# A change to a kernel

A Trainium2 kernel in raw Bass. Each change is traced through the code before it is run; then its result is given, and at the end why.

## The inputs

From the reference program:

~~~python
kernel_name = 'mk_cond_resid_d1_seqx_r2_73e926'
_drawn_inputs = setup_inputs
def setup_inputs(seed: int=0):
    np.random.seed(seed)
    _w = jnp.asarray
    def _rec_inputs():
        import jax
        import jax.numpy as jnp
        _rk = jax.random.key(seed)
        x = 0.0001044 + 1 * jax.random.normal(jax.random.fold_in(_rk, 1), (16, 512, 512), jnp.float32)
        _lenS = 512 - jax.random.randint(jax.random.fold_in(_rk, 7), (16,), 0, max(1, 512 // 4) + 1, jnp.int32)
        _lenS2 = 512 - jax.random.randint(jax.random.fold_in(_rk, 8), (16,), 0, max(1, 512 // 4) + 1, jnp.int32)
        cond_1024 = 0.00141218 + 0.997886 * jax.random.normal(jax.random.fold_in(_rk, 11), (16, 512), jnp.float32)
        return (x, cond_1024)
    x, cond_1024 = _rec_inputs()
    def _L0_cond_setup():
        import jax, jax.numpy as jnp
        import numpy as np
        B, T, C = (64, 256, 512)
        key = jax.random.key(seed)
        ks = jax.random.split(key, 17)
        s_in = 1.0 / np.sqrt(C)
        def lin(kw, kb, fan_in):
            s = 1.0 / np.sqrt(fan_in)
            W = jax.random.uniform(kw, (C, fan_in), jnp.float32, -s, s)
            b = jax.random.uniform(kb, (C,), jnp.float32, -s, s)
            return (W, b)
        Wxz, bxz = lin(ks[0], ks[1], C)
        Whz, bhz = lin(ks[2], ks[3], C)
        Wxr, bxr = lin(ks[4], ks[5], C)
        Whr, bhr = lin(ks[6], ks[7], C)
        Wxh, bxh = lin(ks[8], ks[9], C)
        Whh, bhh = lin(ks[10], ks[11], C)
        Whq, bhq = lin(ks[12], ks[13], C)
        X = jax.random.normal(ks[14], (B, T, C), jnp.float32)
        h0 = jax.random.normal(ks[15], (B, C), jnp.float32)
        return {'X': X, 'h0': h0, 'Wxz': Wxz, 'bxz': bxz, 'Whz': Whz, 'bhz': bhz, 'Wxr': Wxr, 'bxr': bxr, 'Whr': Whr, 'bhr': bhr, 'Wxh': Wxh, 'bxh': bxh, 'Whh': Whh, 'bhh': bhh, 'Whq': Whq, 'bhq': bhq}
    _L0_cond_all = _L0_cond_setup()
    _L0_cond_in = {k: v for k, v in _L0_cond_all.items() if k in ('Wxz', 'bxz', 'Whz', 'bhz', 'Wxr', 'bxr', 'Whr', 'bhr', 'Wxh', 'bxh', 'Whh', 'bhh', 'Whq', 'bhq')}
    del _L0_cond_all
    return {'x': x, 'cond_1024': cond_1024, 'L0_cond_Wxz': _L0_cond_in['Wxz'], 'L0_cond_bxz': _L0_cond_in['bxz'], 'L0_cond_Whz': _L0_cond_in['Whz'], 'L0_cond_bhz': _L0_cond_in['bhz'], 'L0_cond_Wxr': _L0_cond_in['Wxr'], 'L0_cond_bxr': _L0_cond_in['bxr'], 'L0_cond_Whr': _L0_cond_in['Whr'], 'L0_cond_bhr': _L0_cond_in['bhr'], 'L0_cond_Wxh': _L0_cond_in['Wxh'], 'L0_cond_bxh': _L0_cond_in['bxh'], 'L0_cond_Whh': _L0_cond_in['Whh'], 'L0_cond_bhh': _L0_cond_in['bhh'], 'L0_cond_Whq': _L0_cond_in['Whq'], 'L0_cond_bhq': _L0_cond_in['bhq']}
def setup_inputs(seed=0):
    import zlib
    import numpy as np
    out = dict(_drawn_inputs(seed))
    spreads = {}
    factors = {'cond_1024': 3.353,
     'L0_cond_bxz': 22.801,
     'L0_cond_Whz': 4.098,
     'L0_cond_bhz': 24.378,
     'L0_cond_Wxr': 8.0,
     'L0_cond_bxr': 200.0,
     'L0_cond_Whr': 8.0,
     'L0_cond_bhr': 200.0,
     'L0_cond_bxh': 4.701,
     'L0_cond_bhh': 4.614}
    for name, (base, spread) in spreads.items():
        noise = np.random.default_rng([zlib.crc32(name.encode()), seed]).standard_normal(out[name].shape)
        drawn = base * np.exp(spread * noise) if base else spread * noise
        out[name] = jnp.asarray(drawn.astype(out[name].dtype))
    for name, factor in factors.items():
        out[name] = (out[name] * factor).astype(out[name].dtype)
    return out
~~~

## The kernel

This version passes the check below. Parts that the changes do not touch are left out, as marked.

~~~python
from contextlib import ExitStack
import concourse.bass as bass
from concourse import mybir
F32 = mybir.dt.float32
ALU = mybir.AluOpType
ACT = mybir.ActivationFunctionType
PE = mybir.EngineType.PE
P = 128
G = 4
Q = 32
B = 16
C = G * P
R, Z, H = range(3)
PARTS = [(0, 1), (1, 2), (2, 4)]
N = len(PARTS)
BLOCK = 96
HALF = 2 * BLOCK
COLS = 2 * HALF
X_OF = {1: 4, 2: 5, 3: 3, 4: 6, 5: 0, 6: 1, 7: 2}
W_OF = {1: 4, 2: 5, 3: 6, 4: 3, 5: 0, 6: 1, 7: 2}
X_RAW = {(0, 0): 0, (0, 1): 1, (1, 1): 2, (1, 0): 3}
W_RAW = {(0, 0): 0, (1, 0): 1, (1, 1): 2, (0, 1): 3}
FIRST, SECOND = (1, 2, 4), (5, 6, 7, 3)
PLACE = {b: n for n, b in enumerate(FIRST + SECOND)}
V0, V1, U1, T1, T2, T3, T4 = 4, 5, 6, 0, 1, 2, 3
def gru(nc, x_t, x_res, h0, w_x, w_h, w_q, b_gate, b_out, out):
    turns = x_t.shape[0]
    pairs = 4 * turns
    half = G // 2
    YW = P // 2
    with ExitStack() as ctx:
        def sb(name, shape):
            return ctx.enter_context(nc.sbuf_tensor(name, shape, F32))
        def bank(name):
            return ctx.enter_context(nc.psum_tensor(name, [P, 512], F32))
        def sem(name):
            return ctx.enter_context(nc.semaphore(name))
        w_all = sb("w_all", [P, 8, 2 * G * HALF])
# ... lines 39 to 43 left out
        bias_rows = sb("bias_rows", [P, COLS])
# ... lines 45 to 65 left out
        scanned = sb("scanned", [P, 2, G, 3 * B, 2])
        states = scanned[:, :, :, :, 1]
        h0_in = sb("h0_in", [P, G, B])
        zeros = sb("zeros", [P, 512])
# ... lines 70 to 74 left out
        r_gate = sb("r_gate", [P, G, B])
        z_gate = sb("z_gate", [P, G, B])
        u_bank = [bank("u_bank0"), bank("u_bank1")]
        v_bank = bank("v_bank")
        y_bank = bank("y_bank")
        a_bank = bank("a_bank")
        b_bank = bank("b_bank")
        c_bank = bank("c_bank")
        d_bank = bank("d_bank")
        zeros_ready = sem("zeros_ready")
        zeroed = sem("zeroed")
        sums_zeroed = sem("sums_zeroed")
        wx_loaded = [sem("wv_loaded"), sem("wu_loaded")]
        wh_loaded = [sem(f"wh_loaded{g}") for g in range(3)]
        wq_loaded = sem("wq_loaded")
        bias_out_loaded = sem("bias_out_loaded")
        t_ready = {T1: sem("t1_ready"), T2: sem("t2_ready"), T3: sem("t3_ready"), T4: sem("t4_ready")}
        w_sub_made = sem("w_sub_made")
        w_sub3_made = sem("w_sub3_made")
        bias_loaded = sem("bias_loaded")
        biases_in = sem("biases_in")
        bias_ready = sem("bias_ready")
        start_ready = sem("start_ready")
        h0_loaded = sem("h0_loaded")
        h0_ready = sem("h0_ready")
        ones_ready = sem("ones_ready")
# ... lines 101 to 156 left out
        RH = 2 * P
        def flat(t):
            return t.rearrange("p m b -> p (m b)")
        def gate_rows(g, par, rows):
            if g == Z:
                return v_bank[rows, P * par:P * (par + 1)]
            at = 0 if g == R else P
            return u_bank[par][rows, at:at + P]
        def gate_part(g, par, a, b):
            if g == Z:
                return v_bank[:, P * par + Q * a:P * par + Q * b]
            at = 0 if g == R else P
            return u_bank[par][:, at + Q * a:at + Q * b]
        def state_before(c):
            par, s = divmod(c, 2)
            return states[:, 1 - par, :, 2 * B:3 * B] if s == 0 else states[:, par, :, B:2 * B]
        def w_block(slot, j, l):
            return w_all[:, slot].rearrange("p (j t l c) -> p j t l c", j=2, t=G, l=2)[:, j, :, l, :]
        def w_summed(n, slot):
            return w_sub[:, n - 1, slot].rearrange("p (t c) -> p t c", t=G)
        def turn_loop(eng, turn):
            turn(0)
            turn(1)
            with eng.Fori(2, turns - 2) as n:
                turn(n)
            turn(turns - 2, begins=False)
            turn(turns - 1, ends=False, begins=False)
        @block.sync
        def _(sp):
            def load_x(k):
                sp.dma_start(x_all[:, 4:8], x_t[k + 2]).then_inc(x_loaded, 16)
            def load_res(k, par):
                sp.dma_start(y_io[:, par], x_res[k]).then_inc(y_loaded[par], 16)
            def store(k, par):
                sp.wait_ge(y_added, k + 1)
                sp.dma_start(out[k], y_io[:, par]).then_inc(stored[par], 16)
            def turn(n, ends=True, begins=True):
                first = isinstance(n, int) and n == 0
                for odd in range(2):
                    i = 2 * n + odd
                    if odd == 0 and begins and not first:
                        sp.wait_ge(x_sub_made, 4 * n)
                        sp.wait_ge(p4a_done, n)
                        load_x(n)
                    if not first:
                        for par in range(2):
                            sp.wait_ge(stored[par], 16 * (i - 1))
                            load_res(2 * i - 2 + par, par)
                    if not first or odd == 1:
                        for par in range(2):
                            store(2 * i - 2 + par, par)
            sp.dma_start(x_plain[:, 0, 0:2], x_t[0][:, 0:2]).then_inc(x_first_loaded, 16)
            sp.dma_start(w_all[:, 4:6], w_x[:, 0:2]).then_inc(wx_loaded[0], 16)
            sp.dma_start(h0_in[:], h0).then_inc(h0_loaded, 16)
            sp.dma_start(w_all[:, 6:8], w_x[:, 2:4]).then_inc(wx_loaded[1], 16)
            sp.dma_start(x_plain[:, 0, 2:4], x_t[0][:, 2:4]).then_inc(x_second_loaded, 16)
            for g in range(3):
                sp.dma_start(wh[g][:], w_h[g]).then_inc(wh_loaded[g], 16)
            sp.dma_start(x_plain[:, 1], x_t[1]).then_inc(x_rest_loaded, 16)
            load_x(0)
            sp.wait_ge(wh_loaded[Z], 16)
            sp.dma_start(wq[:], w_q).then_inc(wq_loaded, 16)
            sp.dma_start(bias_out[:], b_out).then_inc(bias_out_loaded, 16)
            load_res(0, 0)
            load_res(1, 1)
            for par in range(2):
                sp.dma_start(y_last[:, par], x_res[pairs - 2 + par]).then_inc(y_last_loaded[par], 16)
            turn_loop(sp, turn)
            for par in range(2):
                sp.wait_ge(y_added, pairs - 1 + par)
                sp.dma_start(out[pairs - 2 + par], y_last[:, par]).then_inc(stored[par], 16)
            for par in range(2):
                sp.wait_ge(stored[par], 32 * turns)
        @block.gpsimd
        def _(pool):
            def output_biases():
                pool.wait_ge(bias_out_loaded, 16)
                nc.gpsimd.tensor_copy(bias_q[:, 0:YW], bias_out[:, 0:YW])
                nc.gpsimd.tensor_tensor(bias_q[:, YW:2 * YW], bias_out[:, YW:P], bias_out[:, 0:YW], ALU.subtract)
                nc.gpsimd.memset(bias_q[:, 2 * YW:3 * YW], 0.0).then_inc(bias_q_ready, 1)
# ... lines 237 to 268 left out
            def combine(op, made, z, x, k):
                pool.wait_ge(made, 7 * k + op - 1) if op > 1 or not isinstance(k, int) or k > 0 else None
                of = {1: (x(0, 0), z(1), z(2)), 2: (z(6), z(1), z(6)), 3: (z(3), z(5), z(3)),
                      4: (x(0, 1), z(6), z(3)), 5: (z(7), z(6), z(7)), 6: (x(1, 0), z(7), z(4)),
                      7: (x(1, 1), z(7), z(5))}[op]
                nc.gpsimd.tensor_tensor(*of, ALU.add).then_inc(made, 1)
            def part(i, l, row=None, cols=None):
                at = HALF * cols + BLOCK * l
                if row is None:
                    return x_parts[:].rearrange("p (a i) c -> p a i c", a=2)[:, :, i, at:at + BLOCK]
                return x_parts[:, 2 * row + i, at:at + BLOCK]
# ... lines 280 to 309 left out
            def wait_put(put, count):
                pool.wait_ge(put, count)
            def after_state(t):
                pool.wait_ge(state_ready[N - 1], t + 1)
            def after_sums(i):
                pool.wait_ge(ys4_ready, i + 1)
            def after_reset(t):
                pool.wait_ge(reset_ready[N - 1], t + 1)
            def after_kept(t):
                pool.wait_ge(kept_ready, t + 1)
            def w_t3(m):
                at = slice(m * G * BLOCK, (m + 1) * G * BLOCK)
                nc.gpsimd.tensor_tensor(w_all[:, T3, at], w_all[:, U1, at], w_all[:, 7, at], ALU.subtract
                                        ).then_inc(t_ready[T3], 1)
            def w_sub3(slot):
                if slot in t_ready:
                    pool.wait_ge(t_ready[slot], 4 if slot == T3 else 2 if slot == T4 else 1)
                nc.gpsimd.tensor_tensor(w_summed(3, slot), w_block(slot, 1, 1), w_block(slot, 0, 1), ALU.subtract
                                        ).then_inc(w_sub3_made, 1)
            def start_values():
                pool.wait_ge(bias_ready, 1)
                b1v, b2v, b1u, b2u = (bias_rows[:, BLOCK * m:BLOCK * (m + 1)] for m in range(4))
                to = [start_of[:, m, 0:BLOCK] for m in range(4)]
                nc.gpsimd.tensor_copy(to[0], b1v)
                nc.gpsimd.tensor_tensor(to[1], b2v, b1v, ALU.subtract).then_inc(start_ready, 1)
                nc.gpsimd.tensor_tensor(to[2], b1u, b1v, ALU.subtract)
                nc.gpsimd.tensor_tensor(bias_diff[:], b2u, b1u, ALU.subtract).then_inc(start_ready, 1)
                pool.wait_ge(start_ready, 2)
                nc.gpsimd.tensor_tensor(to[3], bias_diff[:], to[1], ALU.subtract).then_inc(start_ready, 1)
            def turn(n, ends=True, begins=True):
                static = isinstance(n, int)
                first, second = static and n == 0, static and n == 1
# ... lines 342 to 428 left out
                if ends:
# ... lines 430 to 432 left out
                    combine_21(3, n - 1)
            nc.gpsimd.memset(zeros[:], 0.0).then_inc(zeros_ready, 1)
            nc.gpsimd.memset(ones[:], 1.0).then_inc(ones_ready, 1)
            nc.gpsimd.memset(scanned[:], 0.0).then_inc(zeroed, 1)
            nc.gpsimd.memset(scan_by[:], 0.0).then_inc(zeroed, 1)
            nc.gpsimd.memset(reset_state[:], 0.0).then_inc(zeroed, 1)
            nc.gpsimd.memset(h_sums[:], 0.0).then_inc(sums_zeroed, 1)
            nc.gpsimd.memset(wq_sums[:], 0.0).then_inc(sums_zeroed, 1)
            nc.gpsimd.memset(start_of[:], 0.0).then_inc(zeroed, 1)
            pool.wait_ge(zeroed, 4)
            pool.wait_ge(h0_loaded, 16)
            nc.gpsimd.tensor_copy(states[:, 1, :, 2 * B:3 * B], h0_in[:]).then_inc(h0_ready, 1)
            start_values()
            pool.wait_ge(wx_loaded[0], 16)
            pool.wait_ge(wx_loaded[1], 16)
            w_t3(0)
            w_t3(1)
            turn_loop(pool, turn)
        @block.tensor
        def _(pe):
            def x_products(to, a, blocks, only=None):
                x, w = X_OF[a], W_OF[a]
                x_raw = x_all[:, x].rearrange("p (i j q) -> p i j q", i=2, j=2)
                for at, b in enumerate(blocks):
                    if only is not None and at not in only:
                        continue
                    of = {1: x_raw[:, 0, 0], 2: x_raw[:, 0, 1], 4: x_raw[:, 1, 1], 3: x_sub[:, 3, x],
                          5: x_sub[:, 0, x], 6: x_sub[:, 1, x], 7: x_sub[:, 2, x]}[b]
                    by = {1: lambda: w_block(w, 0, 0), 2: lambda: w_block(w, 1, 0), 3: lambda: w_block(w, 1, 1),
                          4: lambda: w_summed(4, w), 5: lambda: w_summed(1, w), 6: lambda: w_summed(2, w),
                          7: lambda: w_summed(3, w)}[b]()
                    for j in range(G):
                        mm = nc.tensor.matmul(to[Q * j:Q * (j + 1), BLOCK * at:BLOCK * (at + 1)], of, by[:, j, :],
                                              start=False, stop=True, skip_group_check=True)
                return mm
            def plain(q, to, cols, width):
                n, p = divmod(q, 4)
                row, i = divmod(p, 2)
                for m in range(G):
                    k, j = divmod(m, 2)
                    x = x_plain[:, n, X_RAW[row, k]].rearrange("p (i j q) -> p i j q", i=2, j=2)[:, i, j]
                    w = [w_all[:, 4 + W_RAW[k, l]].rearrange("p (j t c) -> p j t c", j=2, t=G)[:, j] for l in range(2)]
                    for t in range(G):
                        rows = slice(Q * t, Q * (t + 1))
                        for l in range(2):
                            lo, hi = max(cols, HALF * l), min(cols + width, HALF * (l + 1))
                            if lo < hi:
                                mm = nc.tensor.matmul(to(rows, lo, hi), x, w[l][:, t, lo - HALF * l:hi - HALF * l],
                                                      start=False, stop=(m == G - 1), skip_group_check=True)
                return mm
            def plain_to_gates(q):
                par = q % 2
                plain(q, lambda rows, lo, hi: u_bank[par][rows, lo:hi], 0, RH)
                plain(q, lambda rows, lo, hi: v_bank[rows, P * par + lo - RH:P * par + hi - RH], RH, P)
            def plain_to(q, to):
                plain(q, lambda rows, lo, hi: to[rows, lo:hi], 0, COLS).then_inc(plain_done, 1)
            def y_product(at, of, w):
                for m in range(half):
                    for j in range(G):
                        mm = nc.tensor.matmul(y_bank[Q * j:Q * (j + 1), at:at + YW], of(m), w(m, j), start=False,
                                              stop=(m == half - 1), skip_group_check=True)
                return mm
            def state(par, part):
                return lambda m: states[:, par, part * half + m, B:3 * B]
            def state_sum(n):
                return lambda m: h_sum[n][:, m, :]
            def wq_part(part, col):
                return lambda m, j: wq[:, part * half + m, P * j + col:P * j + col + YW]
            def wq_of(n):
                return lambda m, j: wq_sum[n - 1][:, m, YW * j:YW * (j + 1)]
            def q1():
                y_product(Q16_AT, state(0, 0), wq_part(0, 0)).then_inc(q1_done, 1)
            def q2():
                y_product(Y_AT[0], state(0, 1), wq_part(1, 0)).then_inc(q2_done, 1)
            def q3():
                y_product(Y_AT[0] + YW, state_sum(4), wq_part(1, YW)).then_inc(q34_done, 1)
            def q4():
                y_product(Y_AT[1], state(1, 1), wq_of(4))
            def q5():
                y_product(Q5_AT, state_sum(1), wq_of(1)).then_inc(q57_done, 1)
            def q6():
                y_product(Q16_AT, state_sum(2), wq_of(2)).then_inc(q6_done, 1)
            def q7():
                y_product(Q7_AT, state_sum(3), wq_of(3))
            def project_y(par):
                to, at = ((a_bank, 0), (y_bank, Y_AT[1]))[par]
                for m in range(G):
                    for h, (a, _) in enumerate(PARTS):
                        if m == a:
                            pe.wait_ge(state_ready[h], 2 * pairs - 1 + 2 * par)
                    for j in range(G):
                        mm = nc.tensor.matmul(to[Q * j:Q * (j + 1), at:at + P],
                                              states[:, par, m, B:3 * B], wq[:, m, P * j:P * (j + 1)], start=False,
                                              stop=(m == G - 1), skip_group_check=True)
                return mm
            def recur(g, ready, c, put=None, first=False):
                par, s = divmod(c, 2)
                if first:
                    pe.wait_ge(wh_loaded[g], 16)
                for m in range(G):
                    for h, (a, _) in enumerate(PARTS):
                        if m == a and g == R:
                            pe.wait_ge(state_ready[h], ready)
                        if m == a and g == H:
                            pe.wait_ge(reset_ready[h], ready)
                    if m == G - 1 and put is not None:
                        pe.wait_ge(v_put[par], put)
                    if g == H:
                        of = reset_state[:, m, B:2 * B] if s == 0 else reset_state[:, m, :]
                    else:
                        of = state_before(c)[:, m] if s == 0 else states[:, par, m, 0:2 * B]
                    rows = B if s == 0 else 2 * B
                    for j in range(G):
                        mm = nc.tensor.matmul(gate_rows(g, par, slice(Q * j, Q * j + rows)), of,
                                              wh[g][:, m, P * j:P * (j + 1)], start=False,
                                              stop=(m == G - 1), skip_group_check=True)
                mm.then_inc(pre_done[g], 1)
            def outputs_between(c, i, end=False, first=False):
                if c == 0:
                    pe.wait_ge(ys2_ready, i + 1)
                    q6()
                elif c == 1:
                    pe.wait_ge(q16_copied, i + 1)
                    q7()
                elif c == 2:
                    if end:
                        pe.wait_ge(yv_b_put, i)
                    else:
                        pe.wait_ge(q_filled, i + 1)
                    q4()
                elif not end:
                    pe.wait_ge(yv_a_put, i + 1)
                    q2()
            def outputs_gap(c, i, end=False, first=False):
                if c == 1:
                    if first:
                        pe.wait_ge(yt_ready[0], 2)
                    else:
                        pe.wait_ge(u_put[1], i)
                    q5()
                elif c == 2:
                    pe.wait_ge(ys4_ready, i + 1)
                    if first:
                        pe.wait_ge(wq_loaded, 16)
                    q3()
                    if not end:
                        q1()
                elif c == 3 and end:
                    pe.wait_ge(y_filled, 2)
                    project_y(0).then_inc(y_projected, 1)
            def steps(at, x_gap, within=None, end=False, first=False):
                for c in range(4):
                    if c > 0:
                        recur(R, t + c + 1, c, i if c == 2 and not first else None)
                        if within is not None and c > 1:
                            within(c)
                    if first and c == 0:
                        plain_to(2, a_bank)
                    recur(Z, None, c, first=first and c == 0)
                    if first and c == 0:
                        plain_to(3, b_bank)
                    if c == 0:
                        i, t = at()
                        if within is not None:
                            outputs_between(c, i)
                            within(1)
                            recur(H, t + 1, c)
                            x_gap(c)
                            continue
                    outputs_between(c, i, end, first)
                    recur(H, t + c + 1, c, first=first and c == 0)
                    if c == 3 and not end:
                        pe.wait_ge(u_put[0], i + 1)
                    x_gap(c)
                    outputs_gap(c, i, end, first)
                if not end:
                    recur(R, t + 5, 0, i + 1)
            def plain_gap(c):
                if c == 0:
                    pe.wait_ge(x_rest_loaded, 16)
                elif c >= 2:
                    pe.wait_ge(bank_ready, c - 1)
                plain_to(4 + c, (c_bank, d_bank, a_bank, b_bank)[c])
            def batch_begins(c, k):
                if c == 0:
                    pe.wait_ge(a_started, k)
                    x_products(a_bank, 1, FIRST, (0, 1))
                    pe.wait_ge(w_sub_made, 3)
                    x_products(a_bank, 1, FIRST, (2,)).then_inc(p1a_done, 1)
                elif c == 1:
                    pe.wait_ge(b_put_a, k)
                    x_products(a_bank, 6, FIRST, (0, 1))
                    pe.wait_ge(w_sub_made, 9)
                    x_products(a_bank, 6, FIRST, (2,)).then_inc(p6a_done, 1)
                    x_products(b_bank, 2, FIRST).then_inc(p2a_done, 1)
                elif c == 2:
                    pe.wait_ge(c_put_a, k)
                    x_products(a_bank, 7, FIRST, (0, 1))
                    pe.wait_ge(w_sub_made, 15)
                    x_products(a_bank, 7, FIRST, (2,)).then_inc(p7a_done, 1)
                    x_products(c_bank, 3, FIRST, (0, 1))
                else:
                    x_products(c_bank, 3, FIRST, (2,)).then_inc(p3a_done, 1)
                    pe.wait_ge(b_started_a, k)
                    x_products(b_bank, 5, FIRST, (0,))
                    pe.wait_ge(d_started, k)
                    x_products(b_bank, 5, FIRST, (1,))
                    pe.wait_ge(w_sub_made, 18)
                    x_products(b_bank, 5, FIRST, (2,)).then_inc(p5a_done, 1)
                    pe.wait_ge(x_sub_made, 4 * k)
                    x_products(d_bank, 1, SECOND, (0, 1))
                    pe.wait_ge(w_sub3_made, 1)
                    x_products(d_bank, 1, SECOND, (2, 3)).then_inc(p1d_done, 1)
            def batch_goes_on(c, k):
                if c == 0:
                    pe.wait_ge(b_put_d, k)
                    x_products(d_bank, 6, SECOND, (0, 1))
                    pe.wait_ge(w_sub3_made, 5)
                    x_products(d_bank, 6, SECOND, (2, 3)).then_inc(p6d_done, 1)
                    pe.wait_ge(z22a_out, k)
                    x_products(a_bank, 4, FIRST).then_inc(p4a_done, 1)
                elif c == 1:
                    x_products(b_bank, 2, SECOND).then_inc(p2d_done, 1)
                    pe.wait_ge(c_put_d, k)
                    x_products(d_bank, 7, SECOND, (0,))
                elif c == 2:
                    x_products(d_bank, 7, SECOND, (1, 2, 3)).then_inc(p7d_done, 1)
                    x_products(c_bank, 3, SECOND, (0,))
                else:
                    x_products(c_bank, 3, SECOND, (1, 2, 3)).then_inc(p3d_done, 1)
                    pe.wait_ge(b_started_d, k)
                    x_products(b_bank, 5, SECOND, (0, 1))
                    pe.wait_ge(w_sub3_made, 6)
                    x_products(b_bank, 5, SECOND, (2, 3)).then_inc(p5d_done, 1)
            def batch_ends(k):
                pe.wait_ge(z22d_out, k)
                x_products(d_bank, 4, SECOND, (0, 1))
                pe.wait_ge(w_sub3_made, 7)
                x_products(d_bank, 4, SECOND, (2, 3)).then_inc(p4d_done, 1)
            def last_gap(c):
                if c == 0:
                    batch_ends(turns - 2)
            pe.wait_ge(zeros_ready, 1)
            for j in range(G):
                nc.tensor.matmul(y_bank[Q * j:Q * (j + 1), :], zeros[:, 0:Q], zeros[:], start=True, stop=True)
            pe.wait_ge(ones_ready, 1)
            pe.wait_ge(bias_loaded, 16)
            for to, at, cols in ((b_bank, 0, COLS), (u_bank[0], 0, RH), (v_bank, RH, RH), (u_bank[1], 0, RH),
                                 (a_bank, 0, COLS), (c_bank, 0, COLS), (d_bank, 0, COLS)):
                for j in range(G):
                    mm = nc.tensor.matmul(to[Q * j:Q * (j + 1), 0:cols], ones[:], bias_in[:, j, at:at + cols],
                                          start=True, stop=True)
                if to is b_bank:
                    mm.then_inc(biases_in, 1)
            pe.wait_ge(x_first_loaded, 16)
            pe.wait_ge(wx_loaded[0], 16)
            pe.wait_ge(wx_loaded[1], 16)
            plain_to_gates(0)
            plain_to_gates(1)
            pe.wait_ge(x_second_loaded, 16)
            pe.wait_ge(bias_ready, 1)
            pe.wait_ge(sums_zeroed, 2)
            recur(R, 1, 0, first=True)
            steps(lambda: (0, 0), plain_gap, first=True)
            steps_done, halves, batch, begins = (pe.alloc_register(n) for n in ("steps_done", "halves", "batch", "begins"))
            for register, value in ((steps_done, 4), (halves, 1), (batch, 1), (begins, 1)):
                pe.reg_mov(register, value)
            pe.addr_align(256, offset=0, max_nops=0)
            pe.br("four_steps")
            with nc.body("four_steps", valid_engines=[PE]):
                def now():
                    return (pe.snap(halves, min_val=1, max_val=2 * turns),
                            pe.snap(steps_done, min_val=4, max_val=8 * turns))
                def within(c):
                    if c == 1:
                        batch_now.append(pe.snap(batch, min_val=1, max_val=turns))
                        here.append(pe.mark_branch_hint_location())
                    elif c == 2:
                        pe.reg_add(halves, halves, 1)
                    elif c == 3:
                        pe.reg_add(steps_done, steps_done, 4)
# ... lines 714 to 720 left out
                        if c == 3:
                            pe.reg_mov(begins, 0)
                    with pe.Else():
                        batch_goes_on(c, k)
                        if c == 3:
                            pe.reg_mov(begins, 1)
                            pe.reg_add(batch, batch, 1)
                here, batch_now = [], []
                steps(now, batch_gap, within)
                back = pe.br_lt(steps_done, 8 * turns - 12, on_true="four_steps", on_false="last_steps")
                back.branch_hint(here[0])
            nc.switch_bb("last_steps")
            steps(lambda: (2 * turns - 3, 8 * turns - 12), last_gap)
            steps(lambda: (2 * turns - 2, 8 * turns - 8), lambda c: None)
            steps(lambda: (2 * turns - 1, 8 * turns - 4), lambda c: None, end=True)
            project_y(1).then_inc(y_projected, 1)
        @block.scalar
        def _(act):
            def fill_q():
                nc.scalar.copy(y_bank[:, 0:3 * YW], bias_q[:]).then_inc(q_filled, 1)
            def copy_q1(i):
                act.wait_ge(q1_done, i + 1)
                nc.scalar.copy(y_bank[:, Y_AT[0]:Y_AT[0] + YW], y_bank[:, Q16_AT:Q16_AT + YW]).then_inc(yv_a_put, 1)
            def put_u(par, values):
                nc.scalar.copy(u_bank[par][:, 0:RH], values[:, 0:RH]).then_inc(u_put[par], 1)
            def put_v(par, values):
                nc.scalar.copy(v_bank[:, P * par:P * (par + 1)], values[:, RH:COLS]).then_inc(v_put[par], 1)
            def x_part(p, n):
                row, i = divmod(p, 2)
                if isinstance(n, int) and n < 2:
                    act.wait_ge(plain_out, 4 * n + p - 1)
                    return x_first[:, 4 * n + p - 2]
                act.wait_ge(made_x2, 7 * (n - 2) + (7 if i else 4))
                act.wait_ge(made_21 if row else made_11, 7 * (n - 2) + (7 if i else 4))
                return x_parts[:, p]
            def keep_plain(q):
                act.wait_ge(plain_done, q - 1)
                of = (c_bank, d_bank, a_bank, b_bank)[q % 4]
                nc.scalar.copy(x_first[:, q - 2], of[:, 0:COLS]).then_inc(plain_out, 1)
            n_first, n_second = 3 * BLOCK, 4 * BLOCK
            def start_a(k):
                act.wait_ge(x_loaded, 16 * (k + 1))
                if not isinstance(k, int) or k > 0:
                    act.wait_ge(z21a_out, k)
                nc.scalar.copy(a_bank[:, 0:n_first], start_of[:, 0, 0:n_first]).then_inc(a_started, 1)
            def start_d(k):
                if not isinstance(k, int) or k > 0:
                    act.wait_ge(z21d_out, k)
                nc.scalar.copy(d_bank[:, 0:n_second], start_of[:, 1]).then_inc(d_started, 1)
            def start_b_a(k):
                act.wait_ge(z11a_out, k + 1)
                nc.scalar.copy(b_bank[:, 0:n_first], start_of[:, 2, 0:n_first]).then_inc(b_started_a, 1)
            def start_b_d(k):
                act.wait_ge(z11d_out, k + 1)
                nc.scalar.copy(b_bank[:, 0:n_second], start_of[:, 3]).then_inc(b_started_d, 1)
            def a_to_b(k):
                act.wait_ge(p1a_done, k + 1)
                act.wait_ge(s_ready[2], k + 1)
                if not isinstance(k, int) or k > 0:
                    act.wait_ge(p5d_out, k)
                nc.scalar.copy(b_bank[:, 0:n_first], a_bank[:, 0:n_first]).then_inc(b_put_a, 1)
            def a_to_c(k):
                act.wait_ge(p6a_done, k + 1)
                act.wait_ge(s_ready[3], k + 1)
                act.wait_ge(s_ready[4], k + 1)
                if not isinstance(k, int) or k > 0:
                    act.wait_ge(z12d_out, k)
                nc.scalar.copy(c_bank[:, 0:n_first], a_bank[:, 0:n_first]).then_inc(c_put_a, 1)
            def d_to_b(k):
                act.wait_ge(p1d_done, k + 1)
                act.wait_ge(p5a_out, k + 1)
                nc.scalar.copy(b_bank[:, 0:n_second], d_bank[:, 0:n_second]).then_inc(b_put_d, 1)
            def d_to_c(k):
                act.wait_ge(p6d_done, k + 1)
                act.wait_ge(z12a_out, k + 1)
                nc.scalar.copy(c_bank[:, 0:n_second], d_bank[:, 0:n_second]).then_inc(c_put_d, 1)
            def z_place(z, blocks):
                at = 0 if blocks == n_first else 3
                return z_of[:, z, at:at + blocks // BLOCK].rearrange("p b c -> p (b c)")
            def z11_first(k):
                act.wait_ge(p2a_done, k + 1)
                if not isinstance(k, int) or k > 0:
                    act.wait_ge(made_11, 7 * k)
                nc.scalar.copy(z_place(0, n_first), b_bank[:, 0:n_first]).then_inc(z11a_out, 1)
            def z11_second(k):
                act.wait_ge(p2d_done, k + 1)
                nc.scalar.copy(z_place(0, n_second), b_bank[:, 0:n_second]).then_inc(z11d_out, 1)
            def z21_first(k):
                act.wait_ge(p4a_done, k + 1)
                if not isinstance(k, int) or k > 0:
                    act.wait_ge(made_21, 7 * k)
                nc.scalar.copy(z_place(2, n_first), a_bank[:, 0:n_first]).then_inc(z21a_out, 1)
            def z21_second(k):
                act.wait_ge(p4d_done, k + 1)
                nc.scalar.copy(z_place(2, n_second), d_bank[:, 0:n_second]).then_inc(z21d_out, 1)
            def p5_out_first(k):
                act.wait_ge(p5a_done, k + 1)
                if not isinstance(k, int) or k > 0:
                    act.wait_ge(z22a_out, k)
                    act.wait_ge(z12a_out, k)
                nc.scalar.copy(p5_first[:], b_bank[:, 0:n_first]).then_inc(p5a_out, 1)
            def p5_out_second(k):
                act.wait_ge(p5d_done, k + 1)
                if not isinstance(k, int) or k > 0:
                    act.wait_ge(z22d_out, k)
                    act.wait_ge(z12d_out, k)
                nc.scalar.copy(p5_second[:], b_bank[:, 0:n_second]).then_inc(p5d_out, 1)
            def turn(n, ends=True, begins=True):
                static = isinstance(n, int)
                first = static and n == 0
                last = not ends
                ends = ends and not first
                for s8 in range(8):
# ... lines 834 to 864 left out
                    if c == 2:
# ... lines 866 to 868 left out
                        else:
                            act.wait_ge(y_u_put, i)
                            nc.scalar.copy(y_bank[:, Y_AT[1]:Y_AT[1] + YW], q167[:]).then_inc(yv_b_put, 1)
                        if not end:
                            fill_q()
                    elif c == 3:
# ... lines 875 to 878 left out
                        else:
                            nc.scalar.copy(a_bank[:, 0:P], bias_out[:]).then_inc(y_filled, 1)
                            nc.scalar.copy(y_bank[:, Y_AT[1]:Y_AT[1] + P], bias_out[:]).then_inc(y_filled, 1)
                    for h, (a, b) in enumerate(PARTS):
                        act.wait_ge(r_turned[h], t + 1)
                        nc.scalar.activation(r_gate[:, a:b], pre_t[R][:, a:b, mine], ACT.Sigmoid
                                             ).then_inc(r_ready[h], 1)
                    if first and s8 == 1:
                        act.wait_ge(plain_out, 2)
                        for to in (a_bank, b_bank):
                            nc.scalar.copy(to[:, 0:COLS], bias_rows[:]).then_inc(bank_ready, 1)
                    if s8 in (1, 3, 5) and (not first or s8 > 1):
                        put_u(1 - par, x_part(p + 1, n))
# ... lines 892 to 903 left out
                    nc.scalar.activation(z_gate[:], pre_t[Z][:, :, mine], ACT.Sigmoid).then_inc(z_ready, 1)
                    if c == 0:
                        act.wait_ge(q6_done, i + 1)
                        nc.scalar.copy(q16[:], y_bank[:, Q16_AT:Q16_AT + YW]).then_inc(q16_copied, 1)
                    for h, (a, b) in enumerate(PARTS):
                        act.wait_ge(h_turned[h], t + 1)
                        nc.scalar.activation(cand[:, a:b], pre_t[H][:, a:b, mine], ACT.Tanh
                                             ).then_inc(cand_ready[h], 1)
            act.dma_start(bias_in[:], b_gate).then_inc(bias_loaded, 16)
            act.wait_ge(biases_in, 1)
            nc.scalar.copy(bias_rows[:], b_bank[:, 0:COLS]).then_inc(bias_ready, 1)
            act.wait_ge(bias_ready, 1)
            nc.scalar.activation(sigmoid_first[:], bias_rows[:, 0:B], ACT.Sigmoid)
            turn_loop(act, turn)
        @block.vector
        def _(dve):
            def turn_pre(g, par, part, done):
                a, b = part
                nc.vector.transpose(flat(pre_t[g][:, a:b]), gate_part(g, par, a, b)).then_inc(done, 1)
            def add_y(par, loads, y):
                dve.wait_ge(y_loaded[par], 16 * loads)
                nc.vector.tensor_tensor(y_io[:, par, :], y, y_io[:, par, :], ALU.add).then_inc(y_added, 1)
            def outputs(par):
                return y_bank[:, Y_AT[par]:Y_AT[par] + P]
            def state_sums(i):
# ... lines 929 to 966 left out
            def w_t4(h):
                at = slice(h * G * HALF, (h + 1) * G * HALF)
                dve.wait_ge(t_ready[T2], 1)
                nc.vector.tensor_tensor(w_all[:, T4, at], w_all[:, V1, at], w_all[:, T2, at], ALU.subtract
                                        ).then_inc(t_ready[T4], 1)
            def z_place(z, lo, hi):
                return z_of[:, z, lo:hi].rearrange("p b c -> p (b c)")
            n_first, n_second = 3 * BLOCK, 4 * BLOCK
            def read_x2(k, sums):
                if not isinstance(k, int) or k > 0:
                    dve.wait_ge(made_x2, 7 * k - 7 + sums)
            def z22_first(k):
                dve.wait_ge(p7a_done, k + 1)
                dve.wait_ge(p5a_out, k + 1)
                read_x2(k, 6)
                nc.vector.tensor_tensor(z_place(3, 0, 3), a_bank[:, 0:n_first], p5_first[:], ALU.add
                                        ).then_inc(z22a_out, 1)
            def z12_first(k):
                dve.wait_ge(p3a_done, k + 1)
                dve.wait_ge(p5a_out, k + 1)
                read_x2(k, 6)
                nc.vector.tensor_tensor(z_place(1, 0, 3), c_bank[:, 0:n_first], p5_first[:], ALU.add
                                        ).then_inc(z12a_out, 1)
            def z22_second(k):
                dve.wait_ge(p7d_done, k + 1)
                dve.wait_ge(p5d_out, k + 1)
                read_x2(k, 7)
                nc.vector.tensor_tensor(z_place(3, 3, 7), d_bank[:, 0:n_second], p5_second[:], ALU.add
                                        ).then_inc(z22d_out, 1)
            def z12_second(k):
                dve.wait_ge(p3d_done, k + 1)
                dve.wait_ge(p5d_out, k + 1)
                nc.vector.tensor_tensor(z_place(1, 3, 7), c_bank[:, 0:n_second], p5_second[:], ALU.add
                                        ).then_inc(z12d_out, 1)
            def renew(t, h, par, s):
                a, b = PARTS[h]
                dve.wait_ge(cand_ready[h], t + 1)
                for m in range(a, b):
                    mm = nc.vector.tensor_tensor_scan(
                        scanned[:, par, m, (1 + s) * B:(2 + s) * B, :].rearrange("p b k -> p (b k)"),
                        scan_by[:, m].rearrange("p b k -> p (b k)"), scan_on[:, m].rearrange("p b k -> p (b k)"),
                        0.0, ALU.mult, ALU.add)
                mm.then_inc(state_ready[h], 1)
            def turn(n, ends=True, begins=True):
                static = isinstance(n, int)
                first, second = static and n == 0, static and n == 1
# ... lines 1013 to 1074 left out
                            output_weight_sum(3, 0)
                            output_weight_sum(3, 1)
                        for slot, *which in {2: ((T2, 1),), 4: ((V1, 2, 4),), 5: ((T3, 4),), 6: ((U1, 4), (T1, 1)),
                                             7: ((T4, 1, 2),)}.get(s8, ()):
                            sub_sum(slot, *which)
                    dve.wait_ge(z_ready, t + 1)
                    nc.vector.tensor_tensor(kept, z_gate[:], old, ALU.mult).then_inc(kept_ready, 1)
                    dve.wait_ge(pre_done[H], t + 1)
                    for h in range(N):
                        turn_pre(H, par, PARTS[h], h_turned[h])
                    for h in range(N):
                        renew(t, h, par, s)
            dve.wait_ge(wx_loaded[0], 16)
            dve.wait_ge(wx_loaded[1], 16)
            nc.vector.tensor_tensor(w_all[:, T1], w_all[:, 7], w_all[:, V0], ALU.subtract).then_inc(t_ready[T1], 1)
            dve.wait_ge(t_ready[T1], 1)
            nc.vector.tensor_tensor(w_all[:, T2], w_all[:, U1], w_all[:, T1], ALU.subtract).then_inc(t_ready[T2], 1)
            for ready in (ys2_ready, ys4_ready):
                dve.sem_inc(ready, 1)
            dve.wait_ge(h0_ready, 1)
            for h in range(N):
                dve.sem_inc(state_ready[h], 1)
            turn_loop(dve, turn)
            dve.wait_ge(y_projected, 1)
            dve.wait_ge(y_last_loaded[0], 16)
            nc.vector.tensor_tensor(y_last[:, 0, :], a_bank[:, 0:P], y_last[:, 0, :], ALU.add).then_inc(y_added, 1)
            dve.wait_ge(y_projected, 2)
            dve.wait_ge(y_last_loaded[1], 16)
            nc.vector.tensor_tensor(y_last[:, 1, :], outputs(1), y_last[:, 1, :], ALU.add).then_inc(y_added, 1)
_W = "L0_cond_"
def kernel(**inputs):
# ... lines 1106 to 1110 left out
    batch, steps, chans = x.shape
    pairs = steps // 2
    def by_block(v):
        return v.reshape(*v.shape[:-1], G, Q, G).swapaxes(-1, -2).reshape(v.shape)
    def weight(name, blocked):
        w = _np.asarray(inputs[_W + name]).T.reshape(P, G, C)
        return by_block(w) if blocked else w
    def bias(name):
        return _np.asarray(inputs[_W + name])
    def in_rows(v):
        return _np.repeat(v.reshape(G, -1), Q, axis=0)
    def in_rhz(r, h, z):
        return _np.concatenate([v.reshape(*v.shape[:-1], G, P) for v in (r, h, z)], axis=-1)
    blocks = x.reshape(batch, steps // 8, 2, 2, 2, P, 2, 2).transpose(1, 5, 2, 6, 3, 7, 4, 0)
    rows = _np.stack([blocks[:, :, a, k] for a, k in X_RAW], axis=2)
    w_x = in_rhz(*(weight("Wx" + g, True) for g in "rhz")).reshape(P, 2, 2, G, 2, HALF)
# ... lines 1127 to 1140 left out
    for name, v in data.items():
        v = _np.ascontiguousarray(v)
        arrays[f"in_{name}"] = v
        a[name] = nc.dram_tensor(f"in_{name}", v.shape, _mybir.dt.from_np(v.dtype), kind="ExternalInput").ap()
    out = nc.dram_tensor("out", (pairs, P, P), _mybir.dt.float32, kind="ExternalOutput").ap()
# ... lines 1146 to 1151 left out
~~~

## The check

Each version is built for the chip and then run in the instruction-level simulator with its race detector on. The run must end, and the outputs must be finite and agree with the reference within bounds. A version can fail by a data race, a semaphore race, a deadlock, NaN or inf, wrong values, a read of memory that it has not written, or a refusal by the build. The simulator fills memory that was never written with NaN and refuses most reads of bytes that still belong to an earlier tile.

## Change 1, to the kernel above

~~~diff
--- before.py
+++ after.py
@@ -84,7 +84,9 @@
         zeros_ready = sem("zeros_ready")
         zeroed = sem("zeroed")
         sums_zeroed = sem("sums_zeroed")
-        wx_loaded = [sem("wv_loaded"), sem("wu_loaded")]
+        wx_loaded = [sem(f"wx_loaded{n}") for n in range(4)]
+        rows_put = sem("rows_put")
+        gates_zeroed = sem("gates_zeroed")
         wh_loaded = [sem(f"wh_loaded{g}") for g in range(3)]
         wq_loaded = sem("wq_loaded")
         bias_out_loaded = sem("bias_out_loaded")
@@ -206,9 +208,10 @@
                         for par in range(2):
                             store(2 * i - 2 + par, par)
             sp.dma_start(x_plain[:, 0, 0:2], x_t[0][:, 0:2]).then_inc(x_first_loaded, 16)
-            sp.dma_start(w_all[:, 4:6], w_x[:, 0:2]).then_inc(wx_loaded[0], 16)
-            sp.dma_start(h0_in[:], h0).then_inc(h0_loaded, 16)
-            sp.dma_start(w_all[:, 6:8], w_x[:, 2:4]).then_inc(wx_loaded[1], 16)
+            for n in range(4):
+                sp.dma_start(w_all[:, 4 + n], w_x[:, n]).then_inc(wx_loaded[n], 16)
+                if n == 1:
+                    sp.dma_start(h0_in[:], h0).then_inc(h0_loaded, 16)
             sp.dma_start(x_plain[:, 0, 2:4], x_t[0][:, 2:4]).then_inc(x_second_loaded, 16)
             for g in range(3):
                 sp.dma_start(wh[g][:], w_h[g]).then_inc(wh_loaded[g], 16)
@@ -443,8 +446,8 @@
             pool.wait_ge(h0_loaded, 16)
             nc.gpsimd.tensor_copy(states[:, 1, :, 2 * B:3 * B], h0_in[:]).then_inc(h0_ready, 1)
             start_values()
-            pool.wait_ge(wx_loaded[0], 16)
-            pool.wait_ge(wx_loaded[1], 16)
+            for n in range(4):
+                pool.wait_ge(wx_loaded[n], 16)
             w_t3(0)
             w_t3(1)
             turn_loop(pool, turn)
@@ -465,10 +468,10 @@
                         mm = nc.tensor.matmul(to[Q * j:Q * (j + 1), BLOCK * at:BLOCK * (at + 1)], of, by[:, j, :],
                                               start=False, stop=True, skip_group_check=True)
                 return mm
-            def plain(q, to, cols, width):
+            def plain(q, to, cols, width, parts=range(G)):
                 n, p = divmod(q, 4)
                 row, i = divmod(p, 2)
-                for m in range(G):
+                for m in parts:
                     k, j = divmod(m, 2)
                     x = x_plain[:, n, X_RAW[row, k]].rearrange("p (i j q) -> p i j q", i=2, j=2)[:, i, j]
                     w = [w_all[:, 4 + W_RAW[k, l]].rearrange("p (j t c) -> p j t c", j=2, t=G)[:, j] for l in range(2)]
@@ -480,10 +483,12 @@
                                 mm = nc.tensor.matmul(to(rows, lo, hi), x, w[l][:, t, lo - HALF * l:hi - HALF * l],
                                                       start=False, stop=(m == G - 1), skip_group_check=True)
                 return mm
-            def plain_to_gates(q):
-                par = q % 2
-                plain(q, lambda rows, lo, hi: u_bank[par][rows, lo:hi], 0, RH)
-                plain(q, lambda rows, lo, hi: v_bank[rows, P * par + lo - RH:P * par + hi - RH], RH, P)
+            def plain_to_gates(q, k, l):
+                par, parts = q % 2, range(2 * k, 2 * k + 2)
+                lo, hi = ((0, HALF), (HALF, RH))[l]
+                plain(q, lambda rows, lo, hi: u_bank[par][rows, lo:hi], lo, hi - lo, parts)
+                if l:
+                    plain(q, lambda rows, lo, hi: v_bank[rows, P * par + lo - RH:P * par + hi - RH], RH, P, parts)
             def plain_to(q, to):
                 plain(q, lambda rows, lo, hi: to[rows, lo:hi], 0, COLS).then_inc(plain_done, 1)
             def y_product(at, of, w):
@@ -580,17 +585,15 @@
                 elif c == 3 and end:
                     pe.wait_ge(y_filled, 2)
                     project_y(0).then_inc(y_projected, 1)
-            def steps(at, x_gap, within=None, end=False, first=False):
+            def steps(at, x_gap, within=None, end=False, first=False, last=False):
                 for c in range(4):
                     if c > 0:
                         recur(R, t + c + 1, c, i if c == 2 and not first else None)
                         if within is not None and c > 1:
                             within(c)
                     if first and c == 0:
-                        plain_to(2, a_bank)
+                        plain_to(3, b_bank)
                     recur(Z, None, c, first=first and c == 0)
-                    if first and c == 0:
-                        plain_to(3, b_bank)
                     if c == 0:
                         i, t = at()
                         if within is not None:
@@ -599,8 +602,11 @@
                             recur(H, t + 1, c)
                             x_gap(c)
                             continue
-                    outputs_between(c, i, end, first)
+                    if c == 0 or not last:
+                        outputs_between(c, i, end, first)
                     recur(H, t + c + 1, c, first=first and c == 0)
+                    if c > 0 and last:
+                        outputs_between(c, i, end, first)
                     if c == 3 and not end:
                         pe.wait_ge(u_put[0], i + 1)
                     x_gap(c)
@@ -677,21 +683,32 @@
                 nc.tensor.matmul(y_bank[Q * j:Q * (j + 1), :], zeros[:, 0:Q], zeros[:], start=True, stop=True)
             pe.wait_ge(ones_ready, 1)
             pe.wait_ge(bias_loaded, 16)
-            for to, at, cols in ((b_bank, 0, COLS), (u_bank[0], 0, RH), (v_bank, RH, RH), (u_bank[1], 0, RH),
-                                 (a_bank, 0, COLS), (c_bank, 0, COLS), (d_bank, 0, COLS)):
+            def biases_to(to, at, cols):
                 for j in range(G):
                     mm = nc.tensor.matmul(to[Q * j:Q * (j + 1), 0:cols], ones[:], bias_in[:, j, at:at + cols],
                                           start=True, stop=True)
-                if to is b_bank:
-                    mm.then_inc(biases_in, 1)
+                return mm
+            biases_to(b_bank, 0, COLS).then_inc(biases_in, 1)
+            for bank in (u_bank[0], u_bank[1], v_bank):
+                for j in range(G):
+                    mm = nc.tensor.matmul(bank[Q * j:Q * (j + 1), 0:RH], zeros[:, 0:Q], zeros[:, 0:RH],
+                                          start=True, stop=True)
+                mm.then_inc(gates_zeroed, 1)
             pe.wait_ge(x_first_loaded, 16)
-            pe.wait_ge(wx_loaded[0], 16)
-            pe.wait_ge(wx_loaded[1], 16)
-            plain_to_gates(0)
-            plain_to_gates(1)
+            for n, (k, l) in enumerate(W_RAW):
+                if n == 0:
+                    pe.wait_ge(rows_put, 2)
+                elif n == 2:
+                    for bank in (a_bank, c_bank, d_bank):
+                        biases_to(bank, 0, COLS)
+                    pe.wait_ge(rows_put, 3)
+                pe.wait_ge(wx_loaded[n], 16)
+                plain_to_gates(0, k, l)
+                plain_to_gates(1, k, l)
             pe.wait_ge(x_second_loaded, 16)
             pe.wait_ge(bias_ready, 1)
             pe.wait_ge(sums_zeroed, 2)
+            plain_to(2, a_bank)
             recur(R, 1, 0, first=True)
             steps(lambda: (0, 0), plain_gap, first=True)
             steps_done, halves, batch, begins = (pe.alloc_register(n) for n in ("steps_done", "halves", "batch", "begins"))
@@ -730,9 +747,9 @@
                 back = pe.br_lt(steps_done, 8 * turns - 12, on_true="four_steps", on_false="last_steps")
                 back.branch_hint(here[0])
             nc.switch_bb("last_steps")
-            steps(lambda: (2 * turns - 3, 8 * turns - 12), last_gap)
-            steps(lambda: (2 * turns - 2, 8 * turns - 8), lambda c: None)
-            steps(lambda: (2 * turns - 1, 8 * turns - 4), lambda c: None, end=True)
+            steps(lambda: (2 * turns - 3, 8 * turns - 12), last_gap, last=True)
+            steps(lambda: (2 * turns - 2, 8 * turns - 8), lambda c: None, last=True)
+            steps(lambda: (2 * turns - 1, 8 * turns - 4), lambda c: None, end=True, last=True)
             project_y(1).then_inc(y_projected, 1)
         @block.scalar
         def _(act):
@@ -913,6 +930,12 @@
             act.wait_ge(biases_in, 1)
             nc.scalar.copy(bias_rows[:], b_bank[:, 0:COLS]).then_inc(bias_ready, 1)
             act.wait_ge(bias_ready, 1)
+            for n, bank in enumerate((u_bank[0], u_bank[1])):
+                act.wait_ge(gates_zeroed, n + 1)
+                nc.scalar.copy(bank[:, 0:RH], bias_rows[:, 0:RH]).then_inc(rows_put, 1)
+            act.wait_ge(gates_zeroed, 3)
+            nc.scalar.copy(v_bank[:, 0:P], bias_rows[:, RH:COLS])
+            nc.scalar.copy(v_bank[:, P:2 * P], bias_rows[:, RH:COLS]).then_inc(rows_put, 1)
             nc.scalar.activation(sigmoid_first[:], bias_rows[:, 0:B], ACT.Sigmoid)
             turn_loop(act, turn)
         @block.vector
@@ -1084,8 +1107,8 @@
                         turn_pre(H, par, PARTS[h], h_turned[h])
                     for h in range(N):
                         renew(t, h, par, s)
-            dve.wait_ge(wx_loaded[0], 16)
-            dve.wait_ge(wx_loaded[1], 16)
+            for n in range(4):
+                dve.wait_ge(wx_loaded[n], 16)
             nc.vector.tensor_tensor(w_all[:, T1], w_all[:, 7], w_all[:, V0], ALU.subtract).then_inc(t_ready[T1], 1)
             dve.wait_ge(t_ready[T1], 1)
             nc.vector.tensor_tensor(w_all[:, T2], w_all[:, U1], w_all[:, T1], ALU.subtract).then_inc(t_ready[T2], 1)
~~~

### Trace

1. The hunks, in order.
- Semaphores: `wx_loaded` goes from two to four; `rows_put` and `gates_zeroed` are new.
- SP: four DMAs `w_all[:, 4 + n]` ← `w_x[:, n]`, one semaphore each; the `h0_in` load follows n = 1.
- Pool: waits on all four `wx_loaded`.
- PE `plain`: new argument `parts`.
- PE `plain_to_gates(q, k, l)`: split by contraction half k and column half l; writes `u_bank[par]` and `v_bank`.
- PE `steps`: `plain_to(3, b_bank)` moves before `recur(Z)`; with `last`, `outputs_between` moves after `recur(H)` for c > 0.
- PE prologue: `b_bank` bias, zero matmuls on `u_bank[0]`, `u_bank[1]`, `v_bank`, waits on `rows_put`, biases of `a_bank`, `c_bank`, `d_bank` at n = 2, `plain_to(2, a_bank)` before `recur(R, 1, 0)`.
- PE tail: three `steps` calls get `last=True`.
- ACT prologue: four copies from `bias_rows` into the gate banks.
- DVE: waits on all four `wx_loaded`.

2. Weight loads. Slots 4, 5, 6, 7 get `w_x[:, 0..3]`, the same bytes as the two earlier DMAs. Each DMA has its own semaphore and reaches 16. Pool and DVE wait on all four before reading slots V0, U1 and 7. PE iterates `enumerate(W_RAW)`: n = 0 (0,0), n = 1 (1,0), n = 2 (1,1), n = 3 (0,1), so `W_RAW[k, l]` equals n. Trip n reads slot `4 + n` only if the other l is skipped, which step 3 tests.

3. Column ranges (HALF = 192, RH = 256, COLS = 384). For l = 0, `cols` = 0 and `width` = 192: inner l = 0 gives 0..192; inner l = 1 gives lo = 192, hi = 192, skipped. For l = 1, u part 192..256: inner l = 0 gives lo = 192, hi = 192, skipped; inner l = 1 gives 192..256, weight columns 0..64. The v part 256..384 gives weight columns 64..192, target `P * par` + 0..128. Each trip reads only its own slot, after `pe.wait_ge(wx_loaded[n], 16)`. Columns 0..192 get m = 0,1,2,3; columns 192..384 get m = 2,3,0,1. Every column receives all four terms once.

4. Input x. q = 0, 1 give `row` = 0, so `X_RAW[0, k]` is 0 or 1, inside `x_plain[:, 0, 0:2]`, behind `x_first_loaded`. q = 2, 3 give `row` = 1, slots 3 and 2, behind `pe.wait_ge(x_second_loaded, 16)`, which still precedes `plain_to(2, a_bank)`.

5. The `stop` flag. For columns 192..384, `stop=True` comes at m = 3 in trip n = 2, and trip n = 3 adds m = 0, 1 with `start=False, stop=False`. Does the sum restart? The Trainium skill, "PSUM — Partial Sum Buffer", states that the last-matmul flag has no observable effect and that bits stay set until the next first-matmul on that bank and quadrant. The later matmuls add. `skip_group_check=True` is on each of them.

6. Seeding by ACT. The same page warns that ScalarE writes leave the written-bits alone, so a seed survives only where the bit is set. The zero matmul `bank[Q * j:Q * (j + 1), 0:RH]` has `start=True` and 32 output rows: it clears one quadrant of one bank and sets columns 0..256. After j = 0..3, columns 0..256 are set in all quadrants of the three banks. The `biases_to` calls at n = 2 use `start=True` on other banks only. ACT then writes `u_bank[*][:, 0:256]` and `v_bank[:, 0:256]`, and the `start=False` matmuls add onto the bias. The operands are legal: lhsT `zeros[:, 0:Q]` is 128×32, rhs is 128×256, ACT writes fp32. `zeros` is written by Pool before `zeros_ready`, which PE waits on first.

7. Seed values. `bias_rows` is a copy of `b_bank[:, 0:384]`, built from `bias_in[:, j, 0:384]`. The u banks formerly got `bias_in` columns 0..256, which matches `bias_rows[:, 0:RH]`. `v_bank` formerly got columns 256..512 of `bias_in`; it now gets 256..384 twice. `gate_part(Z, par, ...)` reads `P * par`, and both parities need the same z bias. The lines that build `b_gate` are left out; the printed lines show the z bias in both halves, as the gates require.

8. Bank ordering for the new ACT writes. `gates_zeroed` is incremented by the last matmul of each bank: 1, 2, 3 in order. The Trainium skill, "TensorE: Matmul & The Clock Gate", states that matmuls end in program order. ACT writes `u_bank[0]` after 1, `u_bank[1]` after 2, `v_bank` after 3, while PE works on other banks. PE next writes the u banks after `rows_put` ≥ 2, which both u copies supply. Trips n = 0, 1 have l = 0 and leave `v_bank` alone while ACT fills it. Trip n = 2 waits `rows_put` ≥ 3, incremented by the second v copy. The first v copy has no increment; it is issued earlier on the ACT queue, which the PSUM page calls strict FIFO, and writes disjoint columns. ACT reads `bias_rows` after `act.wait_ge(bias_ready, 1)`. All `rows_put` increments come from ACT, so each wait value has one meaning.

9. Deadlock in the prologue? PE increments `biases_in` and `gates_zeroed` before its first `rows_put` wait. ACT needs only those. No cycle forms.

10. `b_bank` reuse. ACT reads it for `bias_rows`; PE writes `plain_to(3, b_bank)` after `pe.wait_ge(bias_ready, 1)`, which stays ahead of it. `plain_done` is still incremented for q = 2, then 3, then 4 onward, so `keep_plain` sees unchanged counts. `a_bank` is biased at n = 2, before `plain_to(2, a_bank)` on the same engine.

11. The `last` reorder, c > 0. The waits moved behind `recur(H)` are `q16_copied` (c = 1), `q_filled` or `yv_b_put` (c = 2), `yv_a_put` (c = 3). Did `recur(H)` lean on them? It reads `reset_state` and `wh[H]` and writes `u_bank[par]` columns 128..256, behind `reset_ready[h]` ≥ t + c + 1. That signal follows this step's reset gate, hence `recur(R)` on the same bank, and ACT's earlier `put_u`. None of the moved waits concern that bank by name.

12. Do the later products now race? `q7` reads `h_sum[3]` and writes `y_bank`; `q4` reads `states[:, 1, 2:4, B:3B]`; `q2` reads `states[:, 0, 2:4, B:3B]`. `renew` writes `scanned[:, par, m, (1+s)B:(2+s)B]` after `pre_done[H]`, which now fires before these reads. At c = 2, par = 1, s = 0: `renew` writes `states[:, 1, :, B:2B]`, whose m = 2, 3 part is inside what `q4` reads. At c = 3, par = 1, and `q2` reads par 0, which is disjoint.

13. Following `q4` at c = 2. Before the change, `q4` preceded the matmul that increments `pre_done[H]`; DVE's `dve.wait_ge(pre_done[H], t + 1)` then ordered `renew` after it. Now `pre_done[H]` fires first. DVE transposes, ACT computes `cand`, and `renew` waits only on `cand_ready[h]`. PE meanwhile waits on `q_filled` and issues `q4`, which increments nothing. No printed wait between `pre_done[H]` and `renew` names a PE signal later than `recur(H)`. For h = 2, m = 2, 3, `renew` writes `scanned[:, 1, m, 16:32, :]` while `q4` reads `scanned[:, 1, m, 16:48, 1]`. Nothing orders them. Parts of the DVE `turn` are left out, but they precede the `pre_done[H]` wait, and a wait there on `q34_done` for this round would need `q3`, which follows `recur(H)`.

14. Weighing. The prologue closes on `gates_zeroed` and `rows_put`. The tail leaves a write-after-read on `scanned`, first met at c = 2 of the first `last=True` call, t = 8·turns − 10. The eight short matmuls of `q4` probably finish before the scan, so values may stay right, but the unordered pair exists on every schedule. The race detector should stop the run there.

Verdict before the run: it fails with a data race (chance of passing: 10 in 100).

### Result

The version failed with a data race.

~~~text
RaceCondition: Single-core race (core 0)
WRITE(scanned) without proper synchronization with prior op READ(scanned) which is PE instruction #43644, but this WRITE is only synchronized with PE instructions through #43640.
Prior Instruction I-2001 :  PE Matmult out=[dt.float32@y_bank_set+49472:[[512, 32], [1, 64]]] in=[dt.float32@wq_sums_set+1728:[[2048, 128], [1, 64]], dt.float32@scanned_set+609:[[768, 128], [2, 32]]] start_tensor_calc=False stop_tensor_calc=False tile_size=(128, 32) tile_position=(0, 96) 
Current Instruction I-4725 : DVE TensorScalarPtr wait:S[cand_ready2]>=503 out=[dt.float32@scanned_set+608:[[768, 128], [1, 32]]] in=[dt.float32@scan_by_set+64:[[128, 128], [1, 32]], 0, dt.float32@scan_on_set+64:[[128, 128], [1, 32]]] op0=AluOpType.mult reverse0=False op1=AluOpType.add reverse1=False apply_transpose=False is_tensor_scalar_addr=False is_scalar_tensor_tensor=True is_tensor_tensor_scan=True negate_second_output=False 
~~~

## Trying a fix

Step 13 found it. PE #43644, reading `scanned` from 609, is `q4` at m = 2; the DVE write at 608 behind `cand_ready2` ≥ 503 is `renew` at t = 502. Synchronization reaches only #43640. `q4` must precede `recur(H)` again at c = 2.

~~~diff
--- before.py
+++ after.py
@@ -603,8 +603,8 @@
                             x_gap(c)
                             continue
-                    if c == 0 or not last:
+                    if c in (0, 2) or not last:
                         outputs_between(c, i, end, first)
                     recur(H, t + c + 1, c, first=first and c == 0)
-                    if c > 0 and last:
+                    if c in (1, 3) and last:
                         outputs_between(c, i, end, first)
                     if c == 3 and not end:
~~~

With `q4` ahead of `recur(H)`, `pre_done[H]` again covers its reads before `renew` writes, in all three tail calls. The reorder stays at c = 1 and c = 3: `q7` reads `h_sum[3]`, and `q2` reads parity 0 while `renew` writes parity 1. No count changes. Left-out writers of `h_sum` or `y_bank` could still lean on the old order, and the final values are untested, but a clean run up to t = 502 speaks for the prologue. Chance of passing: 87 in 100.

The patched version passed the check.

The check passes with `q4` ahead of `recur(H)` in the tail, which cures the race; the version was not run on a chip. It gives up the reorder at c = 2 and keeps it for `q7` and `q2`, whose left-out neighbours the forecast left open. "`q4` must precede `recur(H)` again" is too strong: a semaphore on `q4`, awaited by DVE before `renew`, would also order the pair.

## Why change 1 failed

The rule comes from the code: with no other signal from PE, a read of the `states` slot that this step's `renew` overwrites is covered only if it is issued before the matmul that raises `pre_done[H]`. In the passing kernel the call of `outputs_between` ahead of `recur(H, ...)` protected `q4`, with no semaphore of its own.

The Trainium skill, "Trainium Architecture — The Big Picture", calls unsynchronized access a hazard: on a chip a late `q4` could read the newer state (not run).

The trace in hindsight. Steps 12 and 13 decided it, and step 14 placed the first occurrence. The failing run settles step 13's doubt about the left-out DVE `turn` lines: for this write they add no PE ordering past #43640.

The patched version keeps the new prologue and passes, so in the simulator steps 5, 7 and 8 hold. Step 7 rested on the unseen `b_gate` and step 11 on the unseen ordering of `put_u`. Step 12 left `q7`'s read of `h_sum[3]` unclosed; the patched version still issues `q7` after `recur(H)` in the tail, and no race was reported. Step 14's remark that `q4` probably finishes first is a guess, not run.

To carry over. When a matmul is moved behind the instruction that increments a completion semaphore, list the slices it reads and writes. Then check, per loop index, whether an engine released by that semaphore, directly or through another engine as here by way of `cand_ready`, overwrites what it reads or touches the PSUM bank and quadrant that it writes, with no other wait that covers the moved matmul.
